# A change to a kernel

A Trainium2 kernel in raw Bass. Each change is traced through the code before it is run; then its result is given, and at the end why.

## The inputs

The reference program's inputs, by name, type and shape:

~~~text
x: float32 [8, 2048, 64]
adj: int32 [2048, 2048]
L0_gnn_W_w: float32 [64, 64]
L0_gnn_W_b: float32 [64]
L0_gnn_a: float32 [128, 2048]
L1_gnn_Wh: float32 [4, 64, 64]
L1_gnn_bh: float32 [4, 64]
L1_gnn_Wo: float32 [64, 256]
L1_gnn_bo: float32 [64]
L1_gnn_gamma: float32 [64]
L1_gnn_beta: float32 [64]
~~~

## The kernel

This version passes the check below. Parts that the changes do not touch are left out, as marked.

~~~python
from contextlib import ExitStack, contextmanager
import concourse.bass as bass
from concourse import mybir
ALU = mybir.AluOpType
ACT = mybir.ActivationFunctionType
AX = mybir.AxisListType
F32 = mybir.dt.float32
F16 = mybir.dt.float16
BF16 = mybir.dt.bfloat16
I32 = mybir.dt.int32
U32 = mybir.dt.uint32
P = 128
B, N, D = 8, 2048, 64
H = 4
NT = N // P
BD = B * D
BANK = 512
MASKED_SCORE = 1e16
EPS = 1e-5
LAYER1 = B * H
INSTANCES = LAYER1 + B
OPERAND_DMAS = 7
def build(nc, x, adj, w0, b0, a, wh, bh, wo, bo, gamma, beta, out):
    ctx = ExitStack()
    with ctx:
        def sb(name, shape, dt):
            return ctx.enter_context(nc.sbuf_tensor(name, shape, dt))
        def dram(name, shape, dt):
            return nc.dram_tensor(name, shape, dt, kind="Internal").ap()
        made = {}
        def sem(name):
            if name not in made:
                made[name] = ctx.enter_context(nc.semaphore(name))
            return made[name]
        h_hi_d = dram("h_hi_d", [INSTANCES * D, N], F16)
        h_lo_d = dram("h_lo_d", [INSTANCES * D, N], F16)
        h_d = dram("h_d", [INSTANCES, P, NT * D], F32)
        cat_d = dram("cat_d", [P, B * NT, H * D], F32)
        out2_d = dram("out2_d", [B, P, NT * D], F32)
        mask = sb("mask", [P, NT * N], BF16)
        xs = sb("xs", [P, B * NT * D], F32)
        x_btc = xs[:, :].rearrange("p (b t c) -> p b t c", b=B, t=NT)
        ident = sb("ident", [P, P], F32)
        ident16 = sb("ident16", [P, P], BF16)
        node_on = sb("node_on", [P, NT], F32)
        w_nat = sb("w_nat", [P, 7 * D], F32)
        w0T2 = sb("w0T2", [P, P], F32)
        whT2 = sb("whT2", [P, H * D], F32)
# ... lines 49 to 56 left out
        q_head = operands[:, 0]
        q_tail = operands[:, 1]
        k_both = operands[:, 2]
        v_rows = sb("v_rows", [P, 2, NT * D], F32)
        scores = sb("scores", [P, 2, N], F32)
        probs = sb("probs", [P, 2, N], F32)
        probsT = sb("probsT", [P, 4, BANK], F32)
        mask_slot = sb("mask_slot", [P, 2, N], BF16)
        outs = sb("outs", [P, 2, NT * D], F32)
        neg_max0 = sb("neg_max0", [P, 2], F32)
        neg_max = sb("neg_max", [P, 2], F32)
        row_sum = sb("row_sum", [P, 2, NT], F32)
        row_inv = sb("row_inv", [P, 2], F32)
        adj_slot = scores[:, :, :].bitcast(I32)
        h_hi = probs[:, :, :].rearrange("p u n -> p (u n)").bitcast(F16)
        h_lo = operands[:, 0:2].rearrange("p a u n -> p (a u n)")
        shifted = k_both[:, 0, 0:2 * BD]
        a_in = v_rows[:, :, :].rearrange("p u n -> p (u n)")
        work = probsT[:, :, :]
        work2 = outs[:, :, :].rearrange("p u n -> p (u n)").rearrange("p (k n) -> p k n", k=4)
        h32 = mask_slot[:, :, :].rearrange("p u n -> p (u n)").bitcast(F32)
        small = sb("small", [P, 4, NT], F32)
        ps = ctx.enter_context(nc.psum_tensor("ps", [P, 8, BANK], F32))
        block = ctx.enter_context(nc.Block())
        def pair(ap):
            return ap.rearrange("p (b c) -> p b c", c=D)
        def attention(first, last, eng, step):
            def head(instance, parity, fresh):
                for t in range(4):
                    def tile(lag, t=t):
                        if t >= lag:
                            return parity, t - lag
                        return None if fresh else (1 - parity, NT + t - lag)
                    step(instance * NT + t, t % 2, instance, t, parity, tile)
            def body(instance, parity):
                with strided(eng, 4, NT, 2) as t:
                    for u in range(2):
                        step(instance * NT + t + u, u, instance, t + u, parity, lambda lag: (parity, t + u - lag))
            head(first, 0, True)
            with strided(eng, first, last - 2, 2) as i:
                for k in range(2):
                    body(i + k, k)
                    head(i + k + 1, 1 - k, False)
            body(last - 2, 0)
            head(last - 1, 1, False)
            body(last - 1, 1)
            for t in range(NT, NT + 3):
                step((last - 1) * NT + t, t % 2, last - 1, None, 1, lambda lag: (1, t - lag) if t - lag < NT else None)
        @contextmanager
        def strided(eng, first, end, by):
            with eng.Fori(first // by, end // by) as i:
                yield i * by
        def col(ap, i, w=1):
            return ap[:, i * w:(i + 1) * w] if isinstance(i, int) else ap[:, bass.ts(i, w)]
        def gate(eng, name):
            eng.sem_inc(sem(f"{name}_gate"), 1)
        def since(eng, s, n):
            if not (isinstance(n, int) and n <= 0):
                eng.wait_ge(s, n)
        def p1_h(u):
            return probs[:, u, 0:2 * H * D].rearrange("p (s n) -> p s n", s=2)
        def p1_hi(u):
            return probs[:, u, 1024:1024 + 256].bitcast(F16).rearrange("p (q n) -> p q n", q=2)
        def p1_lo(u):
            return probs[:, u, 1536:1536 + 256].bitcast(F16).rearrange("p (q n) -> p q n", q=2)
        def p1_x(u):
            return scores[:, u, 0:P]
        def p1_xT(u):
            return scores[:, u, P:2 * P]
        def p2_in(u):
            return scores[:, u, 0:2 * H * D]
        def p2_zT(u):
            return scores[:, u, 512:1024].rearrange("p (k s n) -> p k s n", k=2, s=2)
        def p2_h(u):
            return probs[:, u, 0:2 * D]
        def p2_hi(u):
            return probs[:, u, 128:192].bitcast(F16)
        def p2_lo(u):
            return probs[:, u, 256:320].bitcast(F16)
        f_y, f_c, f_q, f_o = probs[:, 0, 0:1024], probs[:, 0, 1024:2048], probs[:, 1, 0:1024], probs[:, 1, 1024:2048]
        ones16 = k_both[:, 1, 0:P]
        @block.sync
        def _(sp):
# ... lines 140 to 153 left out
            def load_adj(t, u):
                sp.dma_start(adj_slot[:, u, :],
                             adj.rearrange("(p t) m -> p (t m)", t=NT)[:, bass.ts(t, N)]).then_inc(sem(f"adj_loaded{u}"), 16)
# ... lines 157 to 168 left out
            with sp.Fori(0, B) as b:
                with strided(sp, 0, NT // 2, 2) as tp:
                    for u in range(2):
                        k = b * (NT // 2) + tp + u
                        sp.wait_ge(sem("p1_h_copied"), k + 1)
                        for h in range(H):
                            sp.dma_start(h_d[b * H + h][:, bass.ts(tp + u, 2 * D)].rearrange("p (s d) -> p s d", s=2),
                                         p1_h(u)[:, :, h * D:(h + 1) * D]).then_inc(sem(f"p1_stored{u}"), 16)
                        sp.wait_ge(sem("p1_lo"), k + 1)
                        for part, d in ((p1_hi, h_hi_d), (p1_lo, h_lo_d)):
                            for q in range(2):
                                sp.dma_start(d[bass.ds(b * (H * D) + q * P, P), bass.ts(tp + u, 2 * P)],
                                             part(u)[:, q, :]).then_inc(sem(f"p1_stored{u}"), 16)
            for u in range(2):
                sp.wait_ge(sem(f"p1_stored{u}"), 16 * 8 * (B * NT // 4))
            def load(instance, parity):
                s = sem(f"operands{parity}")
                rows_ = bass.ds(instance * D, D) if not isinstance(instance, int) else slice(instance * D, instance * D + D)
                for half in range(2):
                    w = slice(half * D, half * D + D)
                    sp.dma_start(q_head[w, parity, :], h_hi_d[rows_, :]).then_inc(s, 16)
                    sp.dma_start(q_tail[w, parity, :], h_lo_d[rows_, :]).then_inc(s, 16)
                    sp.dma_start(k_both[w, parity, :], (h_lo_d if half else h_hi_d)[rows_, :]).then_inc(s, 16)
                sp.dma_start(v_rows[:, parity, :], h_d[instance]).then_inc(s, 16)
            load(0, 0)
            load(1, 1)
            def finished(i, parity):
                sp.wait_ge(sem("normed"), (i + 1) * NT)
            def serve1(b, h, more):
                i = b * H + h
                finished(i, h % 2)
                sp.dma_start(cat_d[:, bass.ts(b, NT), h * D:(h + 1) * D],
                             outs[:, h % 2, :].rearrange("p (t d) -> p t d", t=NT)).then_inc(sem(f"out_stored{h % 2}"), 16)
                if more:
                    load(i + 2, h % 2)
            with sp.Fori(0, B - 1) as b:
                for h in range(H):
                    serve1(b, h, True)
            for h in range(H):
                serve1(B - 1, h, h < 2)
            for u in range(2):
                sp.wait_ge(sem(f"out_stored{u}"), 16 * (LAYER1 // 2))
            def load_cat(k, u):
                sp.dma_start(p2_in(u), cat_d[:, bass.ts(k, 2), :].rearrange("p t d -> p (t d)")).then_inc(sem(f"p2_in{u}"), 16)
            load_cat(0, 0)
            load_cat(1, 1)
            with strided(sp, 2, B * NT // 2, 2) as k:
                for u in range(2):
                    sp.wait_ge(sem("p2_zT"), k + u - 1)
                    load_cat(k + u, u)
            for u in range(2):
                sp.wait_ge(sem(f"p2_stored{u}"), 16 * 5 * (B * NT // 4))
            load(LAYER1, 0)
            load(LAYER1 + 1, 1)
            def serve2(b, u, more):
                finished(b + LAYER1, u)
                sp.dma_start(out2_d[b], outs[:, u, :]).then_inc(sem(f"out_stored{u}"), 16)
                if more:
                    load(b + LAYER1 + 2, u)
            with strided(sp, 0, B - 2, 2) as b:
                for u in range(2):
                    serve2(b + u, u, True)
            for u in range(2):
                serve2(B - 2 + u, u, False)
            for u in range(2):
                sp.wait_ge(sem(f"out_stored{u}"), 16 * (INSTANCES // 2))
            with sp.Fori(0, B) as b:
                sp.dma_start(f_y, out2_d[b]).then_inc(sem("f_in"), 16)
# ... lines 237 to 240 left out
        def _(pool):
            pool.memset(ident[:, :], 0.0).then_inc(sem("pool_const"), 1)
            pool.memset(node_on[:, :], 1.0).then_inc(sem("pool_const"), 1)
            pool.memset(half_neg[:, :], -0.5).then_inc(sem("pool_const"), 1)
            pool.memset(w0T2[:, :], 0.0).then_inc(sem("w0T2_cleared"), 1)
            pool.memset(shifted[0:1, :], 0.0).then_inc(sem("shift_cleared"), 1)
            pool.wait_ge(sem("pool_const"), 3)
            pool.affine_select(out=ident[:, :], in_=ident[:, :], compare_op=ALU.not_equal, fill=1.0,
                               base=0, pattern=[[-1, P]], channel_multiplier=1).then_inc(sem("pool_const"), 1)
            pool.memset(node_on[0:1, 0:1], 0.0).then_inc(sem("pool_const"), 1)
            pool.wait_ge(sem("pool_const"), 5)
            pool.tensor_copy(ident16[:, :], ident[:, :]).then_inc(sem("pool_const"), 1)
            pool.wait_ge(sem("x_loaded"), 16 * B)
            with strided(pool, 0, NT, 2) as t:
                for u in range(2):
                    pool.wait_ge(sem("xT"), t + u)
                    gate(pool, "pool")
                    pool.tensor_copy(pair(work[:, u, :]), x_btc[:, :, t + u, :]).then_inc(sem("x_staged"), 1)
            with pool.Fori(0, NT) as i:
                pool.wait_ge(sem("a_var"), i + 1)
                pool.tensor_tensor(small[:, 3, 0:B], small[:, 2, 0:B], half_neg[:, 0:B], ALU.pow).then_inc(sem("a_rstd"), 1)
            pool.wait_ge(sem("x1_done"), NT)
            with strided(pool, 0, B * NT // 2, 2) as k:
                for u in range(2):
                    pool.wait_ge(sem("p1_xT"), k + u)
                    gate(pool, "pool")
                    pool.tensor_copy(p1_x(u), col(xs, k + u, P)).then_inc(sem("p1_x"), 1)
            def step(g, u, instance, t, parity, tile):
                if t is None:
                    return
                since(pool, sem("masked1"), g - 1)
                gate(pool, "pool")
                pool.tensor_copy(mask_slot[:, u, :].bitcast(U32), col(mask, t, N).bitcast(U32)).then_inc(sem("mask_staged"), 1)
            pool.wait_ge(sem("mask_ready"), NT)
            attention(0, LAYER1, pool, step)
            with pool.Fori(0, B) as b:
                with strided(pool, 0, NT // 2, 2) as tp:
                    for u in range(2):
                        k = b * (NT // 2) + tp + u
                        pool.wait_ge(sem("p2_h_copied"), k + 1)
                        pool.dma_start(h_d[b + LAYER1][:, bass.ts(tp + u, 2 * D)], p2_h(u)).then_inc(sem(f"p2_stored{u}"), 16)
                        pool.wait_ge(sem("p2_lo"), k + 1)
                        for part, d in ((p2_hi, h_hi_d), (p2_lo, h_lo_d)):
                            for s in range(2):
                                pool.dma_start(d[bass.ds((b + LAYER1) * D, D), bass.ds((tp + u) * (2 * P) + s * P, P)],
                                               part(u)[s * D:(s + 1) * D, :]).then_inc(sem(f"p2_stored{u}"), 16)
            attention(LAYER1, INSTANCES, pool, step)
            with pool.Fori(0, 2 * B) as i:
                pool.wait_ge(sem("f_var"), i + 1)
                pool.tensor_tensor(small[:, 3, :], small[:, 2, :], half_neg[:, :], ALU.pow).then_inc(sem("f_rstd"), 1)
        @block.tensor
        def _(pe):
            pe.wait_ge(sem("pool_const"), 6)
            pe.wait_ge(sem("weights_loaded"), 16 * 10)
            pe.transpose(ps[0:D, 0, 0:D], w_nat[0:D, 0:D], ident[0:D, 0:D])
            for k in range(2):
# ... lines 297 to 327 left out
            with strided(pe, 0, NT // 4, 2) as sweep:
                for u in range(2):
                    pe.wait_ge(sem("neigh_free"), 4 * (sweep + u) + 4)
                    pe.wait_ge(sem("mask_made"), 1)
                    def products(t, hi, lo, start, stop):
                        for j in range(4):
                            m = mask[:, bass.ds(t * N + (sweep + u) * (4 * P) + j * P, P)]
                            pe.matmul(ps[:, 4 * u + j, :], m, hi, start=start, stop=False)
                            last = pe.matmul(ps[:, 4 * u + j, :], m, lo, start=False, stop=stop)
                        return last
# ... lines 338 to 342 left out
                    products(NT - 1, h_hi[:, (NT - 2) * BD:(NT - 1) * BD], h_lo[:, (NT - 2) * BD:(NT - 1) * BD],
                             False, True).then_inc(sem("neigh_ready"), 1)
            pe.wait_ge(sem("x1_done"), NT)
            with strided(pe, 0, B * NT // 2, 2) as k:
                for u in range(2):
                    pe.wait_ge(sem("p1_x"), k + u + 1)
                    pe.wait_ge(sem("p1_xT_copied"), k + u)
                    pe.transpose(ps[:, u, 0:P], p1_x(u), ident[:, :]).then_inc(sem("p1_xT"), 1)
                    pe.wait_ge(sem("p1_xT_copied"), k + u + 1)
                    pe.wait_ge(sem("p1_h_copied"), k + u)
                    for s in range(2):
                        last = pe.matmul(ps[:, 2 + 2 * u + s, 0:H * D], p1_xT(u)[s * D:(s + 1) * D, :],
                                         whT2[s * D:(s + 1) * D, :], start=True, stop=True)
                    last.then_inc(sem("p1_h"), 1)
                    pe.wait_ge(sem("p1_h_copied"), k + u + 1)
                    pe.wait_ge(sem("p1_lo"), k + u)
                    for q in range(2):
                        for s in range(2):
                            last = pe.transpose(ps[:, 6 + u, (2 * q + s) * P:(2 * q + s + 1) * P],
                                                p1_h(u)[:, s, q * P:(q + 1) * P], ident[:, :])
                    last.then_inc(sem("p1_hT"), 1)
            def step(g, u, instance, t, parity, tile):
                def half(c):
                    since(pe, sem(f"masked{c}"), g)
                    for q in range(2):
                        o = ps[:, 2 * c + q, :]
                        w = slice((2 * c + q) * BANK, (2 * c + q + 1) * BANK)
                        k = col(k_both[:, parity], t, P)
                        pe.matmul(o, k, q_head[:, parity, w], start=True, stop=False)
                        last = pe.matmul(o, k, q_tail[:, parity, w], start=False, stop=True)
                    last.then_inc(sem(f"scores{c}"), 1)
                lagged = tile(2)
                def turn(q):
                    bank = 4 + q % 3
                    since(pe, sem(f"turned_copied{(3, 1, 2, 0)[q]}"), g - 1 if q == 3 else g - 2)
                    for j in range(4):
                        c = 4 * q + j
                        last = pe.transpose(ps[:, bank, j * P:(j + 1) * P], probs[:, u, c * P:(c + 1) * P], ident[:, :])
                    last.then_inc(sem(f"turned{q}"), 1)
                def weigh(q, old):
                    pe.wait_ge(sem(f"turned_copied{q}"), g - 1)
                    for j in range(4):
                        c = 4 * q + j
                        last = pe.matmul(ps[:, 7, 0:D], probsT[:, q, j * P:(j + 1) * P],
                                         v_rows[:, old, c * D:(c + 1) * D], start=(c == 0), stop=(c == NT - 1))
                    return last
                if t is not None:
                    if isinstance(t, int) and t == 0:
                        pe.wait_ge(sem(f"operands{parity}"), (instance - parity) * (8 * OPERAND_DMAS) + 16 * OPERAND_DMAS)
                    half(0)
                if lagged:
                    pe.wait_ge(sem("exp_done"), g - 1)
                    turn(0)
                    turn(1)
                    turn(2)
                if t is not None:
                    half(1)
                if lagged:
                    since(pe, sem("normed"), g - 2)
                    weigh(0, lagged[0])
                    turn(3)
                    weigh(1, lagged[0])
                    weigh(2, lagged[0])
                    weigh(3, lagged[0]).then_inc(sem("weighed"), 1)
            attention(0, LAYER1, pe, step)
            with strided(pe, 0, B * NT // 2, 2) as k:
                for u in range(2):
# ... lines 410 to 414 left out
                                                p2_in(u)[:, s * H * D + kk * P:s * H * D + (kk + 1) * P], ident[:, :])
                    last.then_inc(sem("p2_zT"), 1)
                    pe.wait_ge(sem("p2_zT_copied"), k + u + 1)
                    pe.wait_ge(sem("p2_h_copied"), k + u)
                    for s in range(2):
                        for kk in range(2):
                            last = pe.matmul(ps[:, 2 + u, s * D:(s + 1) * D], p2_zT(u)[:, kk, s, :], woT[:, kk, :],
                                             start=(kk == 0), stop=(kk == 1))
                    last.then_inc(sem("p2_h"), 1)
                    pe.wait_ge(sem("p2_h_copied"), k + u + 1)
                    pe.wait_ge(sem("p2_lo"), k + u)
                    pe.transpose(ps[:, 4 + u, 0:P], p2_h(u), ident[:, :]).then_inc(sem("p2_hT"), 1)
            attention(LAYER1, INSTANCES, pe, step)
        @block.scalar
        def _(act):
            act.wait_ge(sem("a_turned"), 4)
            for q in range(4):
                act.copy(aT[:, 4 * q:4 * q + 4, :], ps[:, 2 + q, :].rearrange("p (j n) -> p j n", j=4)).then_inc(sem("a_copied"), 1)
            with strided(act, 0, NT, 2) as t:
                for u in range(2):
                    act.wait_ge(sem("xT"), t + u + 1)
                    act.wait_ge(sem("h_ready"), t + u)
                    act.copy(work2[:, u, :], ps[:, 4 + u, :]).then_inc(sem("xT_copied"), 1)
                    act.wait_ge(sem("h32"), t + u + 1)
                    act.activation(h_hi[:, bass.ts(t + u, BD)], h32[:, u * BD:(u + 1) * BD], ACT.Copy,
                                   scale=node_on[:, bass.ds(t + u, 1)]).then_inc(sem("hi_made"), 1)
            act.wait_ge(sem("hsum_ready"), 1)
            act.copy(hsum[:, :], ps[:, 4, :]).then_inc(sem("hsum_copied"), 1)
            with act.Fori(0, NT) as i:
                act.wait_ge(sem("a_centred"), i + 1)
                act.square(work[:, 3, :], work[:, 2, :]).then_inc(sem("a_squared"), 1)
            with strided(act, 0, B * NT // 2, 2) as k:
                for u in range(2):
                    act.wait_ge(sem("p1_xT"), k + u + 1)
                    act.copy(p1_xT(u), ps[:, u, 0:P]).then_inc(sem("p1_xT_copied"), 1)
                    act.wait_ge(sem("p1_h"), k + u + 1)
                    act.wait_ge(sem(f"p1_stored{u}"), k * 64)
                    act.copy(p1_h(u), ps[:, 2 + 2 * u:4 + 2 * u, 0:H * D]).then_inc(sem("p1_h_copied"), 1)
                    act.wait_ge(sem("p1_hT"), k + u + 1)
                    act.copy(p1_hi(u), ps[:, 6 + u, :].rearrange("p (q n) -> p q n", q=2)).then_inc(sem("p1_hi"), 1)
            def step(g, u, instance, t, parity, tile):
                if tile(1):
                    old, tt = tile(1)
                    act.wait_ge(sem("masked1"), g)
                    since(act, sem("turned3"), g - 2)
                    act.activation(probs[:, 1 - u, :], scores[:, 1 - u, :], ACT.Exp, bias=neg_max[:, 1 - u:2 - u], scale=-1.0,
                                   accum_out=col(row_sum[:, old], tt)).then_inc(sem("exp_done"), 1)
                if tile(2):
                    for q in (0, 2):
                        act.wait_ge(sem(f"turned{q}"), g - 1)
                        since(act, sem("weighed"), g - 2)
                        act.copy(probsT[:, q, :], ps[:, 4 + q % 3, :]).then_inc(sem(f"turned_copied{q}"), 1)
            attention(0, LAYER1, act, step)
            with strided(act, 0, B * NT // 2, 2) as k:
                for u in range(2):
                    act.wait_ge(sem("p2_zT"), k + u + 1)
                    for kk in range(2):
                        last = act.activation(p2_zT(u)[:, kk], ps[:, u, kk * 2 * P:(kk + 1) * 2 * P].rearrange("p (s n) -> p s n", s=2),
                                              ACT.Identity, bias=bh_col[:, kk:kk + 1])
                    last.then_inc(sem("p2_biased"), 1)
                    act.wait_ge(sem("p2_h"), k + u + 1)
                    act.wait_ge(sem(f"p2_stored{u}"), k * 40)
                    act.copy(p2_h(u), ps[:, 2 + u, 0:2 * D]).then_inc(sem("p2_h_copied"), 1)
                    act.wait_ge(sem("p2_hT"), k + u + 1)
                    act.copy(p2_hi(u), ps[:, 4 + u, 0:P]).then_inc(sem("p2_hi"), 1)
            attention(LAYER1, INSTANCES, act, step)
            with act.Fori(0, B) as b:
                for k in range(2):
                    act.wait_ge(sem("f_centred"), 2 * b + k + 1)
                    act.square(f_q, f_c).then_inc(sem("f_squared"), 1)
        @block.vector
        def _(dve):
# ... lines 487 to 548 left out
            with dve.Fori(0, NT) as t:
# ... lines 550 to 552 left out
                m = mask[:, bass.ts(t, N)]
                dve.tensor_scalar(m, m, -1.0, MASKED_SCORE, ALU.add, ALU.mult).then_inc(sem("mask_ready"), 1)
            with strided(dve, 0, B * NT // 2, 2) as k:
                for u in range(2):
                    dve.wait_ge(sem("p1_hi"), k + u + 1)
                    dve.tensor_tensor(p1_lo(u), ps[:, 6 + u, :].rearrange("p (q n) -> p q n", q=2), p1_hi(u), ALU.subtract).then_inc(sem("p1_lo"), 1)
            def step(g, u, instance, t, parity, tile):
                def masked(c):
                    dve.wait_ge(sem(f"scores{c}"), g + 1)
                    if c == 1:
                        dve.wait_ge(sem("masked0"), g + 1)
                    w = slice(c * 2 * BANK, (c + 1) * 2 * BANK)
                    if c == 0:
                        dve.wait_ge(sem("mask_staged"), g + 1)
                        since(dve, sem("exp_done"), g - 1)
                    gate(dve, "dve")
                    start = 3.0e38 if c == 0 else neg_max0[:, u:u + 1]
                    dve.tensor_tensor_reduce(scores[:, u, w], ps[:, 2 * c:2 * c + 2, :].rearrange("p a n -> p (a n)"), mask_slot[:, u, w],
                                             -1.0, start, ALU.add, ALU.min,
                                             (neg_max0 if c == 0 else neg_max)[:, u:u + 1]).then_inc(sem(f"masked{c}"), 1)
                def copy(q):
                    dve.wait_ge(sem(f"turned{q}"), g - 1)
                    since(dve, sem("weighed"), g - 2)
                    dve.tensor_copy(probsT[:, q, :], ps[:, 4 + q % 3, :]).then_inc(sem(f"turned_copied{q}"), 1)
                if t is not None:
                    masked(0)
                if tile(3):
                    old, tt = tile(3)
                    dve.wait_ge(sem("inverse"), g - 2)
                    dve.wait_ge(sem("weighed"), g - 2)
                    if isinstance(tt, int) and tt == 0:
                        since(dve, sem(f"out_stored{parity}"), (instance - parity) * 8)
                    dve.tensor_scalar(col(outs[:, old], tt, D), ps[:, 7, 0:D], row_inv[:, 1 - u:2 - u], None, ALU.mult).then_inc(sem("normed"), 1)
                if tile(2):
                    copy(1)
                if t is not None:
                    masked(1)
                if tile(2):
                    old, tt = tile(2)
                    dve.reciprocal(row_inv[:, u:u + 1], col(row_sum[:, old], tt)).then_inc(sem("inverse"), 1)
                    copy(3)
            attention(0, LAYER1, dve, step)
            with strided(dve, 0, B * NT // 2, 2) as k:
                for u in range(2):
                    dve.wait_ge(sem("p2_biased"), k + u + 1)
                    z = scores[:, u, 512:1024]
                    dve.scalar_tensor_tensor(z, z, 0.2, z, ALU.mult, ALU.max).then_inc(sem("p2_zT_copied"), 1)
                    dve.wait_ge(sem("p2_hi"), k + u + 1)
                    dve.tensor_tensor(p2_lo(u), ps[:, 4 + u, 0:P], p2_hi(u), ALU.subtract).then_inc(sem("p2_lo"), 1)
            attention(LAYER1, INSTANCES, dve, step)
            def grid(ap):
                return ap.rearrange("p (t c) -> p t c", c=D)
            def spread(ap):
                return ap.rearrange("p (t o) -> p t o", o=1).to_broadcast([P, NT, D])
            def row(k):
                return rows[:, k:k + 1, :].to_broadcast([P, NT, D])
# ... lines 609 to 636 left out
_INS = ['x', 'adj', 'L0_gnn_W_w', 'L0_gnn_W_b', 'L0_gnn_a', 'L1_gnn_Wh', 'L1_gnn_bh', 'L1_gnn_Wo', 'L1_gnn_bo',
        'L1_gnn_gamma', 'L1_gnn_beta']
def kernel(**inputs):
# ... lines 640 to 645 left out
    for name in _INS:
        v = _np.ascontiguousarray(inputs[name])
        arrays[f"in_{name}"] = v
        args.append(nc.dram_tensor(f"in_{name}", v.shape, _mybir.dt.from_np(v.dtype), kind="ExternalInput").ap())
    args.append(nc.dram_tensor("out_0", (B, N, D), F32, kind="ExternalOutput").ap())
# ... lines 651 to 654 left out
~~~

## The check

Each version is built for the chip and then run in the instruction-level simulator with its race detector on. The run must end, and the outputs must be finite and agree with the reference within bounds. A version can fail by a data race, a semaphore race, a deadlock, NaN or inf, wrong values, a read of memory that it has not written, or a refusal by the build. The simulator fills memory that was never written with NaN and refuses most reads of bytes that still belong to an earlier tile.

## Change 1, to the kernel above

~~~diff
--- before.py
+++ after.py
@@ -15,11 +15,12 @@
 NT = N // P
 BD = B * D
 BANK = 512
+SCALE = 32768.0
 MASKED_SCORE = 1e16
 EPS = 1e-5
 LAYER1 = B * H
 INSTANCES = LAYER1 + B
-OPERAND_DMAS = 7
+OPERAND_DMAS = 8
 def build(nc, x, adj, w0, b0, a, wh, bh, wo, bo, gamma, beta, out):
     ctx = ExitStack()
     with ctx:
@@ -32,9 +33,14 @@
             if name not in made:
                 made[name] = ctx.enter_context(nc.semaphore(name))
             return made[name]
-        h_hi_d = dram("h_hi_d", [INSTANCES * D, N], F16)
-        h_lo_d = dram("h_lo_d", [INSTANCES * D, N], F16)
-        h_d = dram("h_d", [INSTANCES, P, NT * D], F32)
+        hT_hi_d = dram("hT_hi_d", [LAYER1 * D, N], F16)
+        hT_lo_d = dram("hT_lo_d", [LAYER1 * D, N], F16)
+        h_hi_d = dram("h_hi_d", [P, B * NT, H * D], F16)
+        h_lo_d = dram("h_lo_d", [P, B * NT, H * D], F16)
+        h2T_hi_d = dram("h2T_hi_d", [B * D, N], F16)
+        h2T_lo_d = dram("h2T_lo_d", [B * D, N], F16)
+        h2_hi_d = dram("h2_hi_d", [P, B * NT * D], F16)
+        h2_lo_d = dram("h2_lo_d", [P, B * NT * D], F16)
         cat_d = dram("cat_d", [P, B * NT, H * D], F32)
         out2_d = dram("out2_d", [B, P, NT * D], F32)
         mask = sb("mask", [P, NT * N], BF16)
@@ -42,6 +48,7 @@
         x_btc = xs[:, :].rearrange("p (b t c) -> p b t c", b=B, t=NT)
         ident = sb("ident", [P, P], F32)
         ident16 = sb("ident16", [P, P], BF16)
+        ident_h = sb("ident_h", [P, P], F16)
         node_on = sb("node_on", [P, NT], F32)
         w_nat = sb("w_nat", [P, 7 * D], F32)
         w0T2 = sb("w0T2", [P, P], F32)
@@ -57,10 +64,12 @@
         q_head = operands[:, 0]
         q_tail = operands[:, 1]
         k_both = operands[:, 2]
-        v_rows = sb("v_rows", [P, 2, NT * D], F32)
+        v_parts = sb("v_parts", [P, 2, 2, NT * D], F16)
+        v_hi, v_lo = v_parts[:, 0], v_parts[:, 1]
         scores = sb("scores", [P, 2, N], F32)
         probs = sb("probs", [P, 2, N], F32)
-        probsT = sb("probsT", [P, 4, BANK], F32)
+        probsT = sb("probsT", [P, 2, 4, BANK], F16)
+        probsT_hi, probsT_lo = probsT[:, 0], probsT[:, 1]
         mask_slot = sb("mask_slot", [P, 2, N], BF16)
         outs = sb("outs", [P, 2, NT * D], F32)
         neg_max0 = sb("neg_max0", [P, 2], F32)
@@ -71,8 +80,8 @@
         h_hi = probs[:, :, :].rearrange("p u n -> p (u n)").bitcast(F16)
         h_lo = operands[:, 0:2].rearrange("p a u n -> p (a u n)")
         shifted = k_both[:, 0, 0:2 * BD]
-        a_in = v_rows[:, :, :].rearrange("p u n -> p (u n)")
-        work = probsT[:, :, :]
+        a_in = v_parts[:, :, :, :].rearrange("p a u n -> p (a u n)").bitcast(F32)
+        work = probsT[:, :, :, :].rearrange("p a k n -> p (a k n)").bitcast(F32).rearrange("p (k n) -> p k n", k=4)
         work2 = outs[:, :, :].rearrange("p u n -> p (u n)").rearrange("p (k n) -> p k n", k=4)
         h32 = mask_slot[:, :, :].rearrange("p u n -> p (u n)").bitcast(F32)
         small = sb("small", [P, 4, NT], F32)
@@ -113,12 +122,16 @@
         def since(eng, s, n):
             if not (isinstance(n, int) and n <= 0):
                 eng.wait_ge(s, n)
-        def p1_h(u):
-            return probs[:, u, 0:2 * H * D].rearrange("p (s n) -> p s n", s=2)
+        def part16(u, at, n):
+            return probs[:, u, at // 2:(at + n) // 2].bitcast(F16)
         def p1_hi(u):
-            return probs[:, u, 1024:1024 + 256].bitcast(F16).rearrange("p (q n) -> p q n", q=2)
+            return part16(u, 0, 512)
         def p1_lo(u):
-            return probs[:, u, 1536:1536 + 256].bitcast(F16).rearrange("p (q n) -> p q n", q=2)
+            return part16(u, 512, 512)
+        def p1_hiT(u):
+            return part16(u, 1024, 512)
+        def p1_loT(u):
+            return part16(u, 1536, 512)
         def p1_x(u):
             return scores[:, u, 0:P]
         def p1_xT(u):
@@ -127,12 +140,16 @@
             return scores[:, u, 0:2 * H * D]
         def p2_zT(u):
             return scores[:, u, 512:1024].rearrange("p (k s n) -> p k s n", k=2, s=2)
-        def p2_h(u):
-            return probs[:, u, 0:2 * D]
         def p2_hi(u):
-            return probs[:, u, 128:192].bitcast(F16)
+            return part16(u, 0, P)
         def p2_lo(u):
-            return probs[:, u, 256:320].bitcast(F16)
+            return part16(u, P, P)
+        def p2_hiT(u):
+            return part16(u, 2 * P, P)
+        def p2_loT(u):
+            return part16(u, 3 * P, P)
+        def ps16(bank, at, n):
+            return ps[:, bank, at // 2:(at + n) // 2].bitcast(F16)
         f_y, f_c, f_q, f_o = probs[:, 0, 0:1024], probs[:, 0, 1024:2048], probs[:, 1, 0:1024], probs[:, 1, 1024:2048]
         ones16 = k_both[:, 1, 0:P]
         @block.sync
@@ -170,37 +187,47 @@
                 with strided(sp, 0, NT // 2, 2) as tp:
                     for u in range(2):
                         k = b * (NT // 2) + tp + u
-                        sp.wait_ge(sem("p1_h_copied"), k + 1)
-                        for h in range(H):
-                            sp.dma_start(h_d[b * H + h][:, bass.ts(tp + u, 2 * D)].rearrange("p (s d) -> p s d", s=2),
-                                         p1_h(u)[:, :, h * D:(h + 1) * D]).then_inc(sem(f"p1_stored{u}"), 16)
                         sp.wait_ge(sem("p1_lo"), k + 1)
                         for part, d in ((p1_hi, h_hi_d), (p1_lo, h_lo_d)):
-                            for q in range(2):
-                                sp.dma_start(d[bass.ds(b * (H * D) + q * P, P), bass.ts(tp + u, 2 * P)],
-                                             part(u)[:, q, :]).then_inc(sem(f"p1_stored{u}"), 16)
+                            sp.dma_start(d[:, bass.ts(k, 2), :],
+                                         part(u).rearrange("p (s n) -> p s n", s=2)).then_inc(sem(f"p1_stored{u}"), 16)
+                        sp.wait_ge(sem("p1_hiT"), k + 1)
+                        sp.wait_ge(sem("p1_loT"), k + 1)
+                        for part, d in ((p1_hiT, hT_hi_d), (p1_loT, hT_lo_d)):
+                            sp.dma_start(d[bass.ts(b, H * D), bass.ts(tp + u, 2 * P)].rearrange("(q p) n -> p q n", q=2),
+                                         part(u).rearrange("p (q n) -> p q n", q=2)).then_inc(sem(f"p1_stored{u}"), 16)
             for u in range(2):
-                sp.wait_ge(sem(f"p1_stored{u}"), 16 * 8 * (B * NT // 4))
-            def load(instance, parity):
+                sp.wait_ge(sem(f"p1_stored{u}"), 16 * 4 * (B * NT // 4))
+            def load(instance, parity, hT_hi, hT_lo, h_hi_rows, h_lo_rows):
                 s = sem(f"operands{parity}")
-                rows_ = bass.ds(instance * D, D) if not isinstance(instance, int) else slice(instance * D, instance * D + D)
+                rows_ = slice(instance * D, instance * D + D) if isinstance(instance, int) else bass.ts(instance, D)
                 for half in range(2):
                     w = slice(half * D, half * D + D)
-                    sp.dma_start(q_head[w, parity, :], h_hi_d[rows_, :]).then_inc(s, 16)
-                    sp.dma_start(q_tail[w, parity, :], h_lo_d[rows_, :]).then_inc(s, 16)
-                    sp.dma_start(k_both[w, parity, :], (h_lo_d if half else h_hi_d)[rows_, :]).then_inc(s, 16)
-                sp.dma_start(v_rows[:, parity, :], h_d[instance]).then_inc(s, 16)
-            load(0, 0)
-            load(1, 1)
+                    sp.dma_start(q_head[w, parity, :], hT_hi[rows_, :]).then_inc(s, 16)
+                    sp.dma_start(q_tail[w, parity, :], hT_lo[rows_, :]).then_inc(s, 16)
+                    sp.dma_start(k_both[w, parity, :], (hT_lo if half else hT_hi)[rows_, :]).then_inc(s, 16)
+                for v, d in ((v_hi, h_hi_rows), (v_lo, h_lo_rows)):
+                    sp.dma_start(v[:, parity, :].rearrange("p (t d) -> p t d", t=NT), d).then_inc(s, 16)
+            def load1(b, h):
+                load(b * H + h, h % 2, hT_hi_d, hT_lo_d,
+                     h_hi_d[:, tiles(b), h * D:(h + 1) * D], h_lo_d[:, tiles(b), h * D:(h + 1) * D])
+            def load2(b, parity):
+                load(b, parity, h2T_hi_d, h2T_lo_d,
+                     *(col(d, b, NT * D).rearrange("p (t d) -> p t d", t=NT) for d in (h2_hi_d, h2_lo_d)))
+            def tiles(b):
+                return slice(b * NT, (b + 1) * NT) if isinstance(b, int) else bass.ts(b, NT)
+            load1(0, 0)
+            load1(0, 1)
             def finished(i, parity):
                 sp.wait_ge(sem("normed"), (i + 1) * NT)
+                gate(sp, "sp")
             def serve1(b, h, more):
                 i = b * H + h
                 finished(i, h % 2)
                 sp.dma_start(cat_d[:, bass.ts(b, NT), h * D:(h + 1) * D],
                              outs[:, h % 2, :].rearrange("p (t d) -> p t d", t=NT)).then_inc(sem(f"out_stored{h % 2}"), 16)
                 if more:
-                    load(i + 2, h % 2)
+                    load1(b + h // 2, (h + 2) % H)
             with sp.Fori(0, B - 1) as b:
                 for h in range(H):
                     serve1(b, h, True)
@@ -217,14 +244,14 @@
                     sp.wait_ge(sem("p2_zT"), k + u - 1)
                     load_cat(k + u, u)
             for u in range(2):
-                sp.wait_ge(sem(f"p2_stored{u}"), 16 * 5 * (B * NT // 4))
-            load(LAYER1, 0)
-            load(LAYER1 + 1, 1)
+                sp.wait_ge(sem(f"p2_stored{u}"), 16 * 6 * (B * NT // 4))
+            load2(0, 0)
+            load2(1, 1)
             def serve2(b, u, more):
                 finished(b + LAYER1, u)
                 sp.dma_start(out2_d[b], outs[:, u, :]).then_inc(sem(f"out_stored{u}"), 16)
                 if more:
-                    load(b + LAYER1 + 2, u)
+                    load2(b + 2, u)
             with strided(sp, 0, B - 2, 2) as b:
                 for u in range(2):
                     serve2(b + u, u, True)
@@ -250,6 +277,7 @@
             pool.memset(node_on[0:1, 0:1], 0.0).then_inc(sem("pool_const"), 1)
             pool.wait_ge(sem("pool_const"), 5)
             pool.tensor_copy(ident16[:, :], ident[:, :]).then_inc(sem("pool_const"), 1)
+            pool.tensor_copy(ident_h[:, :], ident[:, :]).then_inc(sem("pool_const"), 1)
             pool.wait_ge(sem("x_loaded"), 16 * B)
             with strided(pool, 0, NT, 2) as t:
                 for u in range(2):
@@ -270,19 +298,21 @@
                     return
                 since(pool, sem("masked1"), g - 1)
                 gate(pool, "pool")
-                pool.tensor_copy(mask_slot[:, u, :].bitcast(U32), col(mask, t, N).bitcast(U32)).then_inc(sem("mask_staged"), 1)
+                pool.dma_start(mask_slot[:, u, :], col(mask, t, N)).then_inc(sem(f"mask_staged{u}"), 16)
             pool.wait_ge(sem("mask_ready"), NT)
             attention(0, LAYER1, pool, step)
             with pool.Fori(0, B) as b:
                 with strided(pool, 0, NT // 2, 2) as tp:
                     for u in range(2):
                         k = b * (NT // 2) + tp + u
-                        pool.wait_ge(sem("p2_h_copied"), k + 1)
-                        pool.dma_start(h_d[b + LAYER1][:, bass.ts(tp + u, 2 * D)], p2_h(u)).then_inc(sem(f"p2_stored{u}"), 16)
                         pool.wait_ge(sem("p2_lo"), k + 1)
-                        for part, d in ((p2_hi, h_hi_d), (p2_lo, h_lo_d)):
+                        for part, d in ((p2_hi, h2_hi_d), (p2_lo, h2_lo_d)):
+                            pool.dma_start(d[:, bass.ts(k, 2 * D)], part(u)).then_inc(sem(f"p2_stored{u}"), 16)
+                        pool.wait_ge(sem("p2_hiT"), k + 1)
+                        pool.wait_ge(sem("p2_loT"), k + 1)
+                        for part, d in ((p2_hiT, h2T_hi_d), (p2_loT, h2T_lo_d)):
                             for s in range(2):
-                                pool.dma_start(d[bass.ds((b + LAYER1) * D, D), bass.ds((tp + u) * (2 * P) + s * P, P)],
+                                pool.dma_start(d[bass.ts(b, D), bass.ds((tp + u) * (2 * P) + s * P, P)],
                                                part(u)[s * D:(s + 1) * D, :]).then_inc(sem(f"p2_stored{u}"), 16)
             attention(LAYER1, INSTANCES, pool, step)
             with pool.Fori(0, 2 * B) as i:
@@ -290,7 +320,7 @@
                 pool.tensor_tensor(small[:, 3, :], small[:, 2, :], half_neg[:, :], ALU.pow).then_inc(sem("f_rstd"), 1)
         @block.tensor
         def _(pe):
-            pe.wait_ge(sem("pool_const"), 6)
+            pe.wait_ge(sem("pool_const"), 7)
             pe.wait_ge(sem("weights_loaded"), 16 * 10)
             pe.transpose(ps[0:D, 0, 0:D], w_nat[0:D, 0:D], ident[0:D, 0:D])
             for k in range(2):
@@ -349,17 +379,16 @@
                     pe.wait_ge(sem("p1_xT_copied"), k + u)
                     pe.transpose(ps[:, u, 0:P], p1_x(u), ident[:, :]).then_inc(sem("p1_xT"), 1)
                     pe.wait_ge(sem("p1_xT_copied"), k + u + 1)
-                    pe.wait_ge(sem("p1_h_copied"), k + u)
                     for s in range(2):
                         last = pe.matmul(ps[:, 2 + 2 * u + s, 0:H * D], p1_xT(u)[s * D:(s + 1) * D, :],
                                          whT2[s * D:(s + 1) * D, :], start=True, stop=True)
                     last.then_inc(sem("p1_h"), 1)
-                    pe.wait_ge(sem("p1_h_copied"), k + u + 1)
-                    pe.wait_ge(sem("p1_lo"), k + u)
-                    for q in range(2):
-                        for s in range(2):
-                            last = pe.transpose(ps[:, 6 + u, (2 * q + s) * P:(2 * q + s + 1) * P],
-                                                p1_h(u)[:, s, q * P:(q + 1) * P], ident[:, :])
+                    pe.wait_ge(sem("p1_lo"), k + u + 1)
+                    for part, half in ((p1_hi, 0), (p1_lo, 1)):
+                        for q in range(2):
+                            for s in range(2):
+                                last = pe.transpose(ps16(6 + u, half * 512 + (2 * q + s) * P, P),
+                                                    part(u)[:, s * H * D + q * P:s * H * D + (q + 1) * P], ident_h[:, :])
                     last.then_inc(sem("p1_hT"), 1)
             def step(g, u, instance, t, parity, tile):
                 def half(c):
@@ -374,17 +403,19 @@
                 lagged = tile(2)
                 def turn(q):
                     bank = 4 + q % 3
-                    since(pe, sem(f"turned_copied{(3, 1, 2, 0)[q]}"), g - 1 if q == 3 else g - 2)
+                    since(pe, sem(f"part_lo{(3, 1, 2, 0)[q]}"), g - 1 if q == 3 else g - 2)
                     for j in range(4):
                         c = 4 * q + j
                         last = pe.transpose(ps[:, bank, j * P:(j + 1) * P], probs[:, u, c * P:(c + 1) * P], ident[:, :])
                     last.then_inc(sem(f"turned{q}"), 1)
                 def weigh(q, old):
-                    pe.wait_ge(sem(f"turned_copied{q}"), g - 1)
+                    pe.wait_ge(sem(f"part_lo{q}"), g - 1)
                     for j in range(4):
                         c = 4 * q + j
-                        last = pe.matmul(ps[:, 7, 0:D], probsT[:, q, j * P:(j + 1) * P],
-                                         v_rows[:, old, c * D:(c + 1) * D], start=(c == 0), stop=(c == NT - 1))
+                        w, v = slice(j * P, (j + 1) * P), slice(c * D, (c + 1) * D)
+                        pe.matmul(ps[:, 7, 0:D], probsT_hi[:, q, w], v_hi[:, old, v], start=(c == 0), stop=False)
+                        pe.matmul(ps[:, 7, 0:D], probsT_hi[:, q, w], v_lo[:, old, v], start=False, stop=False)
+                        last = pe.matmul(ps[:, 7, 0:D], probsT_lo[:, q, w], v_hi[:, old, v], start=False, stop=(c == NT - 1))
                     return last
                 if t is not None:
                     if isinstance(t, int) and t == 0:
@@ -415,15 +446,14 @@
                                                 p2_in(u)[:, s * H * D + kk * P:s * H * D + (kk + 1) * P], ident[:, :])
                     last.then_inc(sem("p2_zT"), 1)
                     pe.wait_ge(sem("p2_zT_copied"), k + u + 1)
-                    pe.wait_ge(sem("p2_h_copied"), k + u)
                     for s in range(2):
                         for kk in range(2):
                             last = pe.matmul(ps[:, 2 + u, s * D:(s + 1) * D], p2_zT(u)[:, kk, s, :], woT[:, kk, :],
                                              start=(kk == 0), stop=(kk == 1))
                     last.then_inc(sem("p2_h"), 1)
-                    pe.wait_ge(sem("p2_h_copied"), k + u + 1)
-                    pe.wait_ge(sem("p2_lo"), k + u)
-                    pe.transpose(ps[:, 4 + u, 0:P], p2_h(u), ident[:, :]).then_inc(sem("p2_hT"), 1)
+                    pe.wait_ge(sem("p2_lo"), k + u + 1)
+                    pe.transpose(ps16(4 + u, 0, P), p2_hi(u), ident_h[:, :])
+                    pe.transpose(ps16(4 + u, P, P), p2_lo(u), ident_h[:, :]).then_inc(sem("p2_hT"), 1)
             attention(LAYER1, INSTANCES, pe, step)
         @block.scalar
         def _(act):
@@ -448,10 +478,10 @@
                     act.wait_ge(sem("p1_xT"), k + u + 1)
                     act.copy(p1_xT(u), ps[:, u, 0:P]).then_inc(sem("p1_xT_copied"), 1)
                     act.wait_ge(sem("p1_h"), k + u + 1)
-                    act.wait_ge(sem(f"p1_stored{u}"), k * 64)
-                    act.copy(p1_h(u), ps[:, 2 + 2 * u:4 + 2 * u, 0:H * D]).then_inc(sem("p1_h_copied"), 1)
+                    act.wait_ge(sem(f"p1_stored{u}"), k * 32)
+                    act.copy(p1_hi(u).rearrange("p (s n) -> p s n", s=2), ps[:, 2 + 2 * u:4 + 2 * u, 0:H * D]).then_inc(sem("p1_hi"), 1)
                     act.wait_ge(sem("p1_hT"), k + u + 1)
-                    act.copy(p1_hi(u), ps[:, 6 + u, :].rearrange("p (q n) -> p q n", q=2)).then_inc(sem("p1_hi"), 1)
+                    act.copy(p1_hiT(u), ps16(6 + u, 0, 512)).then_inc(sem("p1_hiT"), 1)
             def step(g, u, instance, t, parity, tile):
                 if tile(1):
                     old, tt = tile(1)
@@ -460,10 +490,10 @@
                     act.activation(probs[:, 1 - u, :], scores[:, 1 - u, :], ACT.Exp, bias=neg_max[:, 1 - u:2 - u], scale=-1.0,
                                    accum_out=col(row_sum[:, old], tt)).then_inc(sem("exp_done"), 1)
                 if tile(2):
-                    for q in (0, 2):
+                    for q in range(4):
                         act.wait_ge(sem(f"turned{q}"), g - 1)
                         since(act, sem("weighed"), g - 2)
-                        act.copy(probsT[:, q, :], ps[:, 4 + q % 3, :]).then_inc(sem(f"turned_copied{q}"), 1)
+                        act.activation(probsT_hi[:, q, :], ps[:, 4 + q % 3, :], ACT.Copy, scale=SCALE).then_inc(sem(f"part_hi{q}"), 1)
             attention(0, LAYER1, act, step)
             with strided(act, 0, B * NT // 2, 2) as k:
                 for u in range(2):
@@ -473,10 +503,10 @@
                                               ACT.Identity, bias=bh_col[:, kk:kk + 1])
                     last.then_inc(sem("p2_biased"), 1)
                     act.wait_ge(sem("p2_h"), k + u + 1)
-                    act.wait_ge(sem(f"p2_stored{u}"), k * 40)
-                    act.copy(p2_h(u), ps[:, 2 + u, 0:2 * D]).then_inc(sem("p2_h_copied"), 1)
+                    act.wait_ge(sem(f"p2_stored{u}"), k * 48)
+                    act.copy(p2_hi(u), ps[:, 2 + u, 0:2 * D]).then_inc(sem("p2_hi"), 1)
                     act.wait_ge(sem("p2_hT"), k + u + 1)
-                    act.copy(p2_hi(u), ps[:, 4 + u, 0:P]).then_inc(sem("p2_hi"), 1)
+                    act.copy(p2_hiT(u), ps16(4 + u, 0, P)).then_inc(sem("p2_hiT"), 1)
             attention(LAYER1, INSTANCES, act, step)
             with act.Fori(0, B) as b:
                 for k in range(2):
@@ -555,7 +585,10 @@
             with strided(dve, 0, B * NT // 2, 2) as k:
                 for u in range(2):
                     dve.wait_ge(sem("p1_hi"), k + u + 1)
-                    dve.tensor_tensor(p1_lo(u), ps[:, 6 + u, :].rearrange("p (q n) -> p q n", q=2), p1_hi(u), ALU.subtract).then_inc(sem("p1_lo"), 1)
+                    dve.tensor_tensor(p1_lo(u).rearrange("p (s n) -> p s n", s=2), ps[:, 2 + 2 * u:4 + 2 * u, 0:H * D],
+                                      p1_hi(u).rearrange("p (s n) -> p s n", s=2), ALU.subtract).then_inc(sem("p1_lo"), 1)
+                    dve.wait_ge(sem("p1_hiT"), k + u + 1)
+                    dve.tensor_copy(p1_loT(u), ps16(6 + u, 512, 512)).then_inc(sem("p1_loT"), 1)
             def step(g, u, instance, t, parity, tile):
                 def masked(c):
                     dve.wait_ge(sem(f"scores{c}"), g + 1)
@@ -563,17 +596,18 @@
                         dve.wait_ge(sem("masked0"), g + 1)
                     w = slice(c * 2 * BANK, (c + 1) * 2 * BANK)
                     if c == 0:
-                        dve.wait_ge(sem("mask_staged"), g + 1)
+                        dve.wait_ge(sem(f"mask_staged{u}"), (g - u) * 8 + 16)
                         since(dve, sem("exp_done"), g - 1)
                     gate(dve, "dve")
                     start = 3.0e38 if c == 0 else neg_max0[:, u:u + 1]
                     dve.tensor_tensor_reduce(scores[:, u, w], ps[:, 2 * c:2 * c + 2, :].rearrange("p a n -> p (a n)"), mask_slot[:, u, w],
                                              -1.0, start, ALU.add, ALU.min,
                                              (neg_max0 if c == 0 else neg_max)[:, u:u + 1]).then_inc(sem(f"masked{c}"), 1)
-                def copy(q):
-                    dve.wait_ge(sem(f"turned{q}"), g - 1)
+                def remainder(q):
+                    dve.wait_ge(sem(f"part_hi{q}"), g - 1)
                     since(dve, sem("weighed"), g - 2)
-                    dve.tensor_copy(probsT[:, q, :], ps[:, 4 + q % 3, :]).then_inc(sem(f"turned_copied{q}"), 1)
+                    dve.scalar_tensor_tensor(probsT_lo[:, q, :], ps[:, 4 + q % 3, :], SCALE, probsT_hi[:, q, :],
+                                             ALU.mult, ALU.subtract).then_inc(sem(f"part_lo{q}"), 1)
                 if t is not None:
                     masked(0)
                 if tile(3):
@@ -582,15 +616,17 @@
                     dve.wait_ge(sem("weighed"), g - 2)
                     if isinstance(tt, int) and tt == 0:
                         since(dve, sem(f"out_stored{parity}"), (instance - parity) * 8)
-                    dve.tensor_scalar(col(outs[:, old], tt, D), ps[:, 7, 0:D], row_inv[:, 1 - u:2 - u], None, ALU.mult).then_inc(sem("normed"), 1)
+                    dve.tensor_scalar(col(outs[:, old], tt, D), ps[:, 7, 0:D], row_inv[:, 1 - u:2 - u], 1.0 / SCALE, ALU.mult, ALU.mult).then_inc(sem("normed"), 1)
                 if tile(2):
-                    copy(1)
+                    remainder(0)
+                    remainder(1)
                 if t is not None:
                     masked(1)
                 if tile(2):
                     old, tt = tile(2)
                     dve.reciprocal(row_inv[:, u:u + 1], col(row_sum[:, old], tt)).then_inc(sem("inverse"), 1)
-                    copy(3)
+                    remainder(2)
+                    remainder(3)
             attention(0, LAYER1, dve, step)
             with strided(dve, 0, B * NT // 2, 2) as k:
                 for u in range(2):
@@ -598,7 +634,9 @@
                     z = scores[:, u, 512:1024]
                     dve.scalar_tensor_tensor(z, z, 0.2, z, ALU.mult, ALU.max).then_inc(sem("p2_zT_copied"), 1)
                     dve.wait_ge(sem("p2_hi"), k + u + 1)
-                    dve.tensor_tensor(p2_lo(u), ps[:, 4 + u, 0:P], p2_hi(u), ALU.subtract).then_inc(sem("p2_lo"), 1)
+                    dve.tensor_tensor(p2_lo(u), ps[:, 2 + u, 0:2 * D], p2_hi(u), ALU.subtract).then_inc(sem("p2_lo"), 1)
+                    dve.wait_ge(sem("p2_hiT"), k + u + 1)
+                    dve.tensor_copy(p2_loT(u), ps16(4 + u, P, P)).then_inc(sem("p2_loT"), 1)
             attention(LAYER1, INSTANCES, dve, step)
             def grid(ap):
                 return ap.rearrange("p (t c) -> p t c", c=D)
~~~

### Trace

**1. The hunks, in order.**
- Constants: `SCALE`; `OPERAND_DMAS` 7→8.
- DRAM: natural and transposed fp16 hi/lo tensors per layer replace `h_d`.
- SBUF: `ident_h`; `v_parts` and `probsT` become fp16 hi/lo pairs of unchanged bytes; `a_in`, `work` become bitcasts.
- Views: `part16` regions of `probs`; `ps16`.
- sp: 4 p1 stores; `load1`/`load2` with 8 DMAs; gate in `finished`; p2 total 6.
- pool: `ident_h` copy; mask staging by DMA on `mask_staged{u}`; 6 p2 stores.
- pe: `pool_const` 7; `p1_h_copied`, `p2_h_copied` waits removed; fp16 transposes into banks 6+u, 4+u; `part_lo` waits; three matmuls per chunk.
- act: hi copies; four `part_hi`; stored counts 32, 48.
- dve: lo and loT; `remainder`; mask wait; `1/SCALE`.

**2. Counts.** `p1_stored{u}`: 4 DMAs give 64 per use, and act with even `k` has k/2 earlier uses, so `k * 32`. The total is 64×32 uses, as written. p2: 2+4=6 DMAs give 96, so `k * 48`. Operands: 3×2+2=8 DMAs give 128 per load; the pe wait is 128 for instance 0 and 256 for instance 2. `mask_staged{u}`: g=0 needs 16, g=1 needs 16, g=2 needs 32. For g=512 the wait is 4112, which is 257 DMAs, and layer 1 issued 256 per slot. `pool_const` now receives 7. All agree.

**3. load1 indices.** For h=0,1, `load1(b, h+2)` is instance i+2. For h=2,3, `load1(b+1, h-2)` is also i+2. Parity is `h % 2`. The last b loads only for h<2, reaching instance 31.

**4. Shapes and legality.** `part16(u,1536,512)` ends at fp32 column 1024 of 2048. `ps16(6+u,512,512)` ends at column 512, the bank's end. The Trainium skill, PSUM — Partial Sum Buffer, states that a transpose writes its input dtype, and that 2-byte elements land correctly in aligned, even, unit-step runs; 128-element runs at multiples of 128 qualify. Act and dve only read fp16 from PSUM, and `remainder` has one PSUM input. Probabilities at most 1 times 32768 fit fp16. `ident_h` is written before pe's wait on 7.

**5. p1, removed `p1_h_copied` wait.** Let j=k+u. The matmul writes banks 2+2u.., last read at j-2 by act (`p1_hi`) and dve (`p1_lo`). In trip j-1 pe waited `p1_lo` ≥ j, and dve had waited `p1_hi` before that, which covers both readers.

Bank 6+u was read at j-2 by `p1_hiT` and `p1_loT`. The pe wait `p1_lo` ≥ j+1 is incremented by a dve instruction later than `p1_loT(j-2)`. That dve copy itself waited `p1_hiT`. Act and dve reads of one bank are separated by `p1_hiT`. The overwrite of `p1_hi(u)` waits on `p1_stored`, which follows `p1_hiT` and so the transposes that read it. Closed.

**6. p2.** The same chain holds: pe waited `p2_lo` ≥ j before writing bank 2+u, and `p2_lo` ≥ j+1 before bank 4+u. `load2` follows the full `p2_stored` wait.

**7. End of p1 into attention.** pe step 0 writes banks 0–3 after `operands0`, which follows all p1 stores, hence `p1_loT`. The pool's first mask DMA waits `mask_ready` ≥ NT as before. Slot reuse waits `masked1` ≥ g-1, the completion of step g-2's second read. No gap here.

**8. Attention buffers.** `turn(q)` waits `part_lo` of the bank's previous occupant (bank 4: q=3 of the prior step, then q=0 of this one), and `part_lo` implies `part_hi`. Writes of `probsT_hi`/`probsT_lo` wait `weighed` ≥ g-2.

**9. Is the new engine order free of cycles?** Take step g=2, the first with `tile(2)`.

pe order: `half(0)`, `turn(0)`, `turn(1)`, `turn(2)`, `half(1)`, `weigh(0)`, `turn(3)`, `weigh(1..3)`.

dve order: `masked(0)`, `remainder(0)`, `remainder(1)`, `masked(1)`, reciprocal, `remainder(2)`, `remainder(3)`.

act order: `wait masked1 ≥ g`, exp of tile g-1, then `part_hi0..3`.

At g=2 act waits `masked1` ≥ 2, met by step 1. Exp completes, `exp_done`=2. pe's turns need `exp_done` ≥ 1. `part_hi0` and `part_hi1` follow `turned0`, `turned1`, so dve's first remainders proceed. `half(1)` waits `masked1` ≥ 2, already met, so `scores1`=3 releases `masked(1)`. `weigh(0)` and `turn(3)` need `part_lo0` ≥ 1, given early. `part_hi3` follows `turned3`; `weigh(2)`, `weigh(3)` get their remainders.

g=3: act's exp waits `masked1` ≥ 3 and `turned3` ≥ 1, both from step 2. dve's norm waits `weighed` ≥ 1 from step 2. pe's `turn(0)` waits `part_lo3` ≥ 1. Every wait points backward or along the chain above, so no cycle forms.

Drain: steps t=16,17 still have `tile(2)`; t=18 has only the norm. Each `part_*` counter gains one per tile, 512 after layer 1. At g=514, `turn(0)` waits `part_lo3` ≥ 512 and `turn(3)` waits `part_lo0` ≥ 513. Consistent.

**10. The reciprocal's neighbours on dve.** It reads `row_sum` of tile g-2, written by act's exp in step g-1, with no `exp_done` wait when t is None. It now follows `remainder(0)`, whose wait `part_hi0` ≥ g-1 follows `turned0`, which follows pe's `exp_done` ≥ g-1. That covers it. It writes `row_inv[:, u]`, last read by the norm in step g-1. pe waits `normed` ≥ g-2 only before `weigh(0)`, and the norm of step g-1 (tile g-4) brings `normed` to g-3. In step g-1 pe waited only g-3, which is exactly the norm of step g-1, before `weigh` and `turn(3)`. Step g's `turned0` follows, so `remainder(0)` carries the order.

**11. New semaphore waits.** Can `mask_staged{u}` be met by different increments? The Trainium skill, DMA: Bandwidth & Descriptors, warns of two DMAs in flight on one semaphore. The next DMA on slot u issues only after `masked1` ≥ g+1, which follows dve's wait and `gate(dve, "dve")`, so one is in flight at a time. At the layer boundary, g=512 waits `masked1` ≥ 511, covering slot 0's last reader at g=510. g=513 waits 512. `operands{parity}` reloads follow `normed`, which follows pe's earlier wait, and `gate(sp, "sp")` sits between. `pool_const`: pe's wait for 7 is the total. Other waiters on `pool_const` ≥ 6 may lie in lines left out.

**12. Values.** hi·hi + hi·lo + lo·hi accumulate in bank 7 with `start` only at c=0; the `1/SCALE` factor undoes the scale. The scores now use transposed hi and lo parts that equal the former split. `h_hi_d[:, ts(k,2), :]` matches `tiles(b)` with k=8b+tp. Transposed rows are b·256+q·128+p, the former layout. For `h2_hi_d`, column k·128 lies in `col(d, b, 1024)`.

**13. Weighing.** Uses of `work`, `a_in` and the semaphore and register totals lie partly in lines left out. Added semaphores are about a dozen against the 256 on the core, of which some are reserved. No traced step yields a fault. The riskiest new access is pe's fp16 transpose into bank 6+u against the earlier `p1_loT` read, closed by `pe.wait_ge(sem("p1_lo"), k + u + 1)`. Residual risks are sp's larger dynamic address arithmetic at build and the new DMA semaphore. The forecast is a pass.

Verdict before the run: it passes the check (chance of passing: 62 in 100).

### Result

The version passed the check.

## Why change 1 passed

A near version failed with a data race:

~~~text
PsumBankConflict: PSUM bank conflict (core 0): Activation READ(ps) and the earlier DVE READ(ps) both use PSUM bank 6, partitions 0-31, and nothing orders them: the earlier instruction is DVE instruction #313 and engine Activation is only synchronized with DVE instructions through #312.
Prior Instruction I-7642 : DVE TensorCopy wait:S[p1_hT]>=R[DVE_tmp_7637] out=[dt.float16@probs_set+1536:[[8192, 128], [1, 512]]] in=[dt.float16@ps_set+6656:[[8192, 128], [1, 512]]]  update:S[p1_loT]++1
Current Instruction I-5981 : ACT TensorCopy wait:S[p1_hT]>=R[Activation_tmp_5971] out=[dt.float16@probs_set+1024:[[8192, 128], [1, 512]]] in=[dt.float16@ps_set+6144:[[8192, 128], [1, 512]]]  update:S[p1_hiT]++1
~~~

From that version to this one:

~~~diff
--- before.py
+++ after.py
@@ -221,4 +221,5 @@
             def finished(i, parity):
                 sp.wait_ge(sem("normed"), (i + 1) * NT)
+                gate(sp, "sp")
             def serve1(b, h, more):
                 i = b * H + h
@@ -297,4 +298,5 @@
                     return
                 since(pool, sem("masked1"), g - 1)
+                gate(pool, "pool")
                 pool.dma_start(mask_slot[:, u, :], col(mask, t, N)).then_inc(sem(f"mask_staged{u}"), 16)
             pool.wait_ge(sem("mask_ready"), NT)
@@ -586,5 +588,5 @@
                     dve.tensor_tensor(p1_lo(u).rearrange("p (s n) -> p s n", s=2), ps[:, 2 + 2 * u:4 + 2 * u, 0:H * D],
                                       p1_hi(u).rearrange("p (s n) -> p s n", s=2), ALU.subtract).then_inc(sem("p1_lo"), 1)
-                    dve.wait_ge(sem("p1_hT"), k + u + 1)
+                    dve.wait_ge(sem("p1_hiT"), k + u + 1)
                     dve.tensor_copy(p1_loT(u), ps16(6 + u, 512, 512)).then_inc(sem("p1_loT"), 1)
             def step(g, u, instance, t, parity, tile):
@@ -634,5 +636,5 @@
                     dve.wait_ge(sem("p2_hi"), k + u + 1)
                     dve.tensor_tensor(p2_lo(u), ps[:, 2 + u, 0:2 * D], p2_hi(u), ALU.subtract).then_inc(sem("p2_lo"), 1)
-                    dve.wait_ge(sem("p2_hT"), k + u + 1)
+                    dve.wait_ge(sem("p2_hiT"), k + u + 1)
                     dve.tensor_copy(p2_loT(u), ps16(4 + u, P, P)).then_inc(sem("p2_loT"), 1)
             attention(LAYER1, INSTANCES, dve, step)
~~~

The tightest place is PSUM bank `6 + u`, which now holds both transposed parts and has two readers. ScalarE runs `act.copy(p1_hiT(u), ps16(6 + u, 0, 512))` and VectorE runs `dve.tensor_copy(p1_loT(u), ps16(6 + u, 512, 512))`.

The deciding rule comes from the Trainium skill, PSUM — Partial Sum Buffer: two engines may not be in one bank and quadrant at once, even when both only read and touch disjoint columns. The message applies the same rule.

In the near version both I-5981 and I-7642 wait only on `p1_hT`, so one PE increment releases both. Their offsets, 6144 and 6656 fp16 elements, are the two halves of bank 6 (6 × 1024 = 6144). `dve.wait_ge(sem("p1_hiT"), k + u + 1)` closes this, because `p1_hiT` is incremented when ScalarE's read completes. In the original kernel, the VectorE read of that bank waited on `p1_hi`, then ScalarE's copy out of it.

Bank `4 + u` has the same shape, with halves at 0 and `P`, closed by `dve.wait_ge(sem("p2_hiT"), k + u + 1)`. The near version waited on `p2_hT` there; its message names only bank 6, so that this pair would conflict too is likely but not shown. The two added `gate` calls do not order these reads. A run on the chip is also not run.

The trace in hindsight. Step 5 decided it: "Act and dve reads of one bank are separated by `p1_hiT`". Step 13 ranked the transpose as riskiest instead of this pair.

One count is off: step 13's "about a dozen" added semaphores is 15 new printed names against 7 dropped. Step 12 drops a term: `k` is 8b+tp+u.

Step 5 ordered the transpose after `p1_loT(j-2)` by VectorE issue order. The explicit chain is `p1_loT`, the stores, `p1_stored{u}` ≥ `k * 32`, `p1_hi`, `p1_lo`.

Steps 11 and 13 rested on left-out lines: other `pool_const` waiters, and uses of `work` and `a_in`. The pass settles these, the address arithmetic at build and `mask_staged{u}`, for the simulator.

To carry over. When a change packs two results into one PSUM bank and quadrant and ScalarE and VectorE each evacuate a part, check that one reader is ordered after the other's completion, for example by a wait on its completion semaphore. A shared wait on the producer leaves the two reads unordered, and disjoint columns do not help.
